# Rescheduling in the attention phase: value copies, bf16 head copies, score-bound matmuls and row transposes

A Trainium2 kernel in raw Bass, reviewed for correctness before it was run.

## The reference

~~~python
import numpy as np
import jax
import jax.numpy as jnp
def _softmax(x, axis=-1):
    return jax.nn.softmax(x, axis=axis)
def _gelu(x):
    return jax.nn.gelu(x, approximate=True)
def _silu(x):
    return jax.nn.silu(x)
def _sigmoid(x):
    return jax.nn.sigmoid(x)
def _layernorm(x, axis=-1, eps=1e-05):
    m = jnp.mean(x, axis=axis, keepdims=True)
    v = jnp.var(x, axis=axis, keepdims=True)
    return (x - m) / jnp.sqrt(v + eps)
def _scatter_add(tgt, idx, src, axis=0):
    return tgt.at[idx].add(src)
def _segment_sum(src, seg, n):
    return jax.ops.segment_sum(src, seg, n)
kernel_name = 'mk_early_fusion_d1_tok_img2048_r4_0b6e7c'
def setup_inputs(seed: int=0):
    np.random.seed(seed)
    _w = jnp.asarray
    def _rec_inputs():
        import jax
        import jax.numpy as jnp
        _rk = jax.random.key(seed)
        x = -0.00340659 + 1.00146 * jax.random.normal(jax.random.fold_in(_rk, 1), (8, 256, 64, 2), jnp.float32)
        txt = 0.000411298 + 0.588087 * jax.random.normal(jax.random.fold_in(_rk, 2), (8, 128, 512), jnp.float32)
        return (x, txt)
    x, txt = _rec_inputs()
    def _L0_tok_setup():
        import jax, jax.numpy as jnp
        import numpy as np
        CH, H, N, N_SSM, SEQ_L = (1, 256, 64, 256, 512)
        def _kernel(C_ri, log_dt, B_ri, inv_A_real, A_imag, L):
            C = C_ri[..., 0] + 1j * C_ri[..., 1]
            B = B_ri[..., 0] + 1j * B_ri[..., 1]
            A = -jnp.exp(inv_A_real) + 1j * A_imag
            rep = log_dt.shape[0] // inv_A_real.shape[0]
            B = jnp.tile(B, (rep, 1))
            A = jnp.tile(A, (rep, 1))
            dt = jnp.exp(log_dt)
            dtA = A * dt[:, None]
            Ct = B[None] * C / (1.0 - dtA / 2) * dt[:, None]
            dA = (1.0 + dtA / 2) / (1.0 - dtA / 2)
            dA_log = jnp.log(dA)
            l = jnp.arange(L, dtype=jnp.float32)
            V = jnp.exp(dA_log[:, :, None] * l)
            K = 2.0 * jnp.einsum('chn,hnl->chl', Ct, V).real
            return K
        key = jax.random.key(seed)
        ks = jax.random.split(key, 5)
        return {'C_ri': jax.random.normal(ks[0], (CH, H, N, 2), dtype=jnp.float32), 'log_dt': jax.random.normal(ks[1], (H,), dtype=jnp.float32), 'B_ri': jax.random.normal(ks[2], (N_SSM, N, 2), dtype=jnp.float32), 'inv_A_real': jax.random.normal(ks[3], (N_SSM, N), dtype=jnp.float32), 'A_imag': jax.random.normal(ks[4], (N_SSM, N), dtype=jnp.float32), 'L': SEQ_L}
    _L0_tok_all = _L0_tok_setup()
    _L0_tok_in = {k: v for k, v in _L0_tok_all.items() if k in ('log_dt', 'B_ri', 'inv_A_real', 'A_imag')}
    del _L0_tok_all
    def _L0_attn_setup():
        import jax, jax.numpy as jnp
        import numpy as np
        B, S, H = (16, 128, 512)
        NH, NKV = (16, 4)
        HD = H // NH
        def _rope_tables(seq_len, dim, dtype):
            inv_freq = 1.0 / 10000.0 ** (jnp.arange(0, dim, 2, dtype=jnp.float32) / dim)
            t = jnp.arange(seq_len, dtype=jnp.float32)
            freqs = jnp.einsum('i,j->ij', t, inv_freq)
            emb = jnp.concatenate([freqs, freqs], axis=-1)
            cos = jnp.cos(emb)[None, None].astype(dtype)
            sin = jnp.sin(emb)[None, None].astype(dtype)
            return (cos, sin)
        def _rotate_half(x):
            x1, x2 = jnp.split(x, 2, axis=-1)
            return jnp.concatenate([-x2, x1], axis=-1)
        key = jax.random.key(seed)
        kx, kq, kk, kv, ko = jax.random.split(key, 5)
        x = jax.random.normal(kx, (B, S, H), dtype=jnp.float32)
        s = 0.02
        Wq = jax.random.normal(kq, (H, H), dtype=jnp.float32) * s
        Wk = jax.random.normal(kk, (NKV * HD, H), dtype=jnp.float32) * s
        Wv = jax.random.normal(kv, (NKV * HD, H), dtype=jnp.float32) * s
        Wo = jax.random.normal(ko, (H, H), dtype=jnp.float32) * s
        return {'x': x, 'Wq': Wq, 'Wk': Wk, 'Wv': Wv, 'Wo': Wo}
    _L0_attn_all = _L0_attn_setup()
    _L0_attn_in = {k: v for k, v in _L0_attn_all.items() if k in ('Wq', 'Wk', 'Wv', 'Wo')}
    del _L0_attn_all
    def _L0_ffn_setup():
        import jax, jax.numpy as jnp
        import numpy as np
        E, K, H, I = (64, 6, 512, 352)
        NS = 2
        IS = NS * I
        CAP = 64
        T_TOKENS = (1, 256)
        SCALE = 0.02
        def _moe_infer(x, gate_w, w_gate, w_up, w_down):
            T = x.shape[0]
            TK = T * K
            logits = x @ gate_w.T
            scores = jax.nn.softmax(logits, axis=-1)
            topk_w, topk_i = jax.lax.top_k(scores, K)
            flat_i = topk_i.reshape(-1)
            flat_w = topk_w.reshape(-1)
            token_ids = jnp.arange(TK, dtype=jnp.int32) // K
            order = jnp.argsort(flat_i)
            sorted_e = flat_i[order]
            counts = jnp.bincount(flat_i, length=E)
            starts = jnp.concatenate([jnp.zeros((1,), counts.dtype), jnp.cumsum(counts)[:-1]])
            pos_sorted = jnp.arange(TK) - starts[sorted_e]
            pos = jnp.zeros((TK,), jnp.int32).at[order].set(pos_sorted.astype(jnp.int32))
            valid = pos < CAP
            slot = jnp.where(valid, pos, CAP)
            buf = jnp.zeros((E, CAP + 1, H), x.dtype).at[flat_i, slot].set(x[token_ids])
            g = jnp.einsum('ech,ehi->eci', buf, w_gate)
            u = jnp.einsum('ech,ehi->eci', buf, w_up)
            y = jnp.einsum('eci,eih->ech', jax.nn.silu(g) * u, w_down)
            out_slots = y[flat_i, slot] * (flat_w * valid)[:, None]
            return out_slots.reshape(T, K, H).sum(axis=1)
        key = jax.random.key(seed)
        ks = jax.random.split(key, 8)
        f32 = jnp.float32
        return {'hidden_states': jax.random.normal(ks[0], (*T_TOKENS, H), f32), 'gate_w': jax.random.normal(ks[1], (E, H), f32) * SCALE, 'w_gate': jax.random.normal(ks[2], (E, H, I), f32) * SCALE, 'w_up': jax.random.normal(ks[3], (E, H, I), f32) * SCALE, 'w_down': jax.random.normal(ks[4], (E, I, H), f32) * SCALE, 'sw_gate': jax.random.normal(ks[5], (H, IS), f32) * SCALE, 'sw_up': jax.random.normal(ks[6], (H, IS), f32) * SCALE, 'sw_down': jax.random.normal(ks[7], (IS, H), f32) * SCALE}
    _L0_ffn_all = _L0_ffn_setup()
    _L0_ffn_in = {k: v for k, v in _L0_ffn_all.items() if k in ('gate_w', 'w_gate', 'w_up', 'w_down', 'sw_gate', 'sw_up', 'sw_down')}
    del _L0_ffn_all
    return {'x': x, 'txt': txt, 'L0_tok_log_dt': _L0_tok_in['log_dt'], 'L0_tok_B_ri': _L0_tok_in['B_ri'], 'L0_tok_inv_A_real': _L0_tok_in['inv_A_real'], 'L0_tok_A_imag': _L0_tok_in['A_imag'], 'L0_attn_Wq': _L0_attn_in['Wq'], 'L0_attn_Wk': _L0_attn_in['Wk'], 'L0_attn_Wv': _L0_attn_in['Wv'], 'L0_attn_Wo': _L0_attn_in['Wo'], 'L0_ffn_gate_w': _L0_ffn_in['gate_w'], 'L0_ffn_w_gate': _L0_ffn_in['w_gate'], 'L0_ffn_w_up': _L0_ffn_in['w_up'], 'L0_ffn_w_down': _L0_ffn_in['w_down'], 'L0_ffn_sw_gate': _L0_ffn_in['sw_gate'], 'L0_ffn_sw_up': _L0_ffn_in['sw_up'], 'L0_ffn_sw_down': _L0_ffn_in['sw_down']}
def reference(x, txt, L0_tok_log_dt, L0_tok_B_ri, L0_tok_inv_A_real, L0_tok_A_imag, L0_attn_Wq, L0_attn_Wk, L0_attn_Wv, L0_attn_Wo, L0_ffn_gate_w, L0_ffn_w_gate, L0_ffn_w_up, L0_ffn_w_down, L0_ffn_sw_gate, L0_ffn_sw_up, L0_ffn_sw_down):
    import jax
    import jax.numpy as jnp
    def _L0_tok_ref(C_ri, log_dt, B_ri, inv_A_real, A_imag, L):
        import jax, jax.numpy as jnp
        import numpy as np
        CH, H, N, N_SSM, SEQ_L = (1, 256, 64, 256, 512)
        def _kernel(C_ri, log_dt, B_ri, inv_A_real, A_imag, L):
            C = C_ri[..., 0] + 1j * C_ri[..., 1]
            B = B_ri[..., 0] + 1j * B_ri[..., 1]
            A = -jnp.exp(inv_A_real) + 1j * A_imag
            rep = log_dt.shape[0] // inv_A_real.shape[0]
            B = jnp.tile(B, (rep, 1))
            A = jnp.tile(A, (rep, 1))
            dt = jnp.exp(log_dt)
            dtA = A * dt[:, None]
            Ct = B[None] * C / (1.0 - dtA / 2) * dt[:, None]
            dA = (1.0 + dtA / 2) / (1.0 - dtA / 2)
            dA_log = jnp.log(dA)
            l = jnp.arange(L, dtype=jnp.float32)
            V = jnp.exp(dA_log[:, :, None] * l)
            K = 2.0 * jnp.einsum('chn,hnl->chl', Ct, V).real
            return K
        return _kernel(C_ri, log_dt, B_ri, inv_A_real, A_imag, L)
    def _L0_attn_ref(x, Wq, Wk, Wv, Wo):
        import jax, jax.numpy as jnp
        import numpy as np
        B, S, H = (16, 128, 512)
        NH, NKV = (16, 4)
        HD = H // NH
        def _rope_tables(seq_len, dim, dtype):
            inv_freq = 1.0 / 10000.0 ** (jnp.arange(0, dim, 2, dtype=jnp.float32) / dim)
            t = jnp.arange(seq_len, dtype=jnp.float32)
            freqs = jnp.einsum('i,j->ij', t, inv_freq)
            emb = jnp.concatenate([freqs, freqs], axis=-1)
            cos = jnp.cos(emb)[None, None].astype(dtype)
            sin = jnp.sin(emb)[None, None].astype(dtype)
            return (cos, sin)
        def _rotate_half(x):
            x1, x2 = jnp.split(x, 2, axis=-1)
            return jnp.concatenate([-x2, x1], axis=-1)
        b, s, _ = x.shape
        scaling = HD ** (-0.5)
        q = jnp.einsum('bsh,oh->bso', x, Wq).reshape(b, s, NH, HD).transpose(0, 2, 1, 3)
        k = jnp.einsum('bsh,oh->bso', x, Wk).reshape(b, s, NKV, HD).transpose(0, 2, 1, 3)
        v = jnp.einsum('bsh,oh->bso', x, Wv).reshape(b, s, NKV, HD).transpose(0, 2, 1, 3)
        cos, sin = _rope_tables(s, HD, x.dtype)
        q = q * cos + _rotate_half(q) * sin
        k = k * cos + _rotate_half(k) * sin
        rep = NH // NKV
        k = jnp.repeat(k, rep, axis=1)
        v = jnp.repeat(v, rep, axis=1)
        scores = jnp.einsum('bhqd,bhkd->bhqk', q, k) * scaling
        attn = jax.nn.softmax(scores, axis=-1)
        out = jnp.einsum('bhqk,bhkd->bhqd', attn, v)
        out = out.transpose(0, 2, 1, 3).reshape(b, s, H)
        return jnp.einsum('bsh,oh->bso', out, Wo)
    def _L0_ffn_ref(hidden_states, gate_w, w_gate, w_up, w_down, sw_gate, sw_up, sw_down):
        import jax, jax.numpy as jnp
        import numpy as np
        E, K, H, I = (64, 6, 512, 352)
        NS = 2
        IS = NS * I
        CAP = 64
        T_TOKENS = (1, 256)
        SCALE = 0.02
        def _moe_infer(x, gate_w, w_gate, w_up, w_down):
            T = x.shape[0]
            TK = T * K
            logits = x @ gate_w.T
            scores = jax.nn.softmax(logits, axis=-1)
            topk_w, topk_i = jax.lax.top_k(scores, K)
            flat_i = topk_i.reshape(-1)
            flat_w = topk_w.reshape(-1)
            token_ids = jnp.arange(TK, dtype=jnp.int32) // K
            order = jnp.argsort(flat_i)
            sorted_e = flat_i[order]
            counts = jnp.bincount(flat_i, length=E)
            starts = jnp.concatenate([jnp.zeros((1,), counts.dtype), jnp.cumsum(counts)[:-1]])
            pos_sorted = jnp.arange(TK) - starts[sorted_e]
            pos = jnp.zeros((TK,), jnp.int32).at[order].set(pos_sorted.astype(jnp.int32))
            valid = pos < CAP
            slot = jnp.where(valid, pos, CAP)
            buf = jnp.zeros((E, CAP + 1, H), x.dtype).at[flat_i, slot].set(x[token_ids])
            g = jnp.einsum('ech,ehi->eci', buf, w_gate)
            u = jnp.einsum('ech,ehi->eci', buf, w_up)
            y = jnp.einsum('eci,eih->ech', jax.nn.silu(g) * u, w_down)
            out_slots = y[flat_i, slot] * (flat_w * valid)[:, None]
            return out_slots.reshape(T, K, H).sum(axis=1)
        orig_shape = hidden_states.shape
        x = hidden_states.reshape(-1, orig_shape[-1])
        y = _moe_infer(x, gate_w, w_gate, w_up, w_down).reshape(orig_shape)
        shared = jax.nn.silu(hidden_states @ sw_gate) * (hidden_states @ sw_up) @ sw_down
        return y + shared
    h = _L0_tok_ref(x, L0_tok_log_dt, L0_tok_B_ri, L0_tok_inv_A_real, L0_tok_A_imag, 512)
    h = jnp.concatenate([h, txt], axis=1)
    h = h + _L0_attn_ref(_layernorm(h, axis=-1), L0_attn_Wq, L0_attn_Wk, L0_attn_Wv, L0_attn_Wo)
    h = h + _L0_ffn_ref(_layernorm(h, axis=-1), L0_ffn_gate_w, L0_ffn_w_gate, L0_ffn_w_up, L0_ffn_w_down, L0_ffn_sw_gate, L0_ffn_sw_up, L0_ffn_sw_down)
    return h
_drawn_inputs = setup_inputs
def setup_inputs(seed=0):
    import zlib
    import numpy as np
    out = dict(_drawn_inputs(seed))
    spreads = {}
    factors = {'L0_attn_Wq': 7.508,
     'L0_attn_Wk': 7.078,
     'L0_attn_Wv': 4.386,
     'L0_attn_Wo': 4.374,
     'L0_ffn_gate_w': 8.0,
     'L0_ffn_w_gate': 8.0,
     'L0_ffn_w_up': 8.0,
     'L0_ffn_w_down': 8.0,
     'L0_ffn_sw_gate': 8.0,
     'L0_ffn_sw_up': 8.0,
     'L0_ffn_sw_down': 8.0}
    for name, (base, spread) in spreads.items():
        noise = np.random.default_rng([zlib.crc32(name.encode()), seed]).standard_normal(out[name].shape)
        drawn = base * np.exp(spread * noise) if base else spread * noise
        out[name] = jnp.asarray(drawn.astype(out[name].dtype))
    for name, factor in factors.items():
        out[name] = (out[name] * factor).astype(out[name].dtype)
    return out
~~~

## The kernel before

This version passed the check below.

Parts that the change does not touch are left out, as marked.

~~~python
from contextlib import ExitStack
import numpy as np
import concourse.bass as bass
from concourse import mybir
F32 = mybir.dt.float32
F32R = mybir.dt.float32r
BF16 = mybir.dt.bfloat16
U32 = mybir.dt.uint32
ALU = mybir.AluOpType
ACT = mybir.ActivationFunctionType
AX = mybir.AxisListType
P = 128
WxT_SIZE = 6144
ARENA = 28544
LATE = 10752
EARLY = 2
SHARED_UNITS = 15
class Arena:
    def __init__(self, nc, name, tensor, base):
        self.nc, self.name, self.tensor, self.base, self.views = nc, name, tensor, base, 0
    def view(self, offset, dims, dtype):
        assert offset + int(np.prod(dims)) <= self.tensor.shape[1]
# ... lines 23 to 63 left out
class Late:
    def __init__(self, arena, KC, D, E, SEQ, CAP, I):
        self.arena = arena
        IC = (I + P - 1) // P
# ... lines 68 to 85 left out
def load_down(sp, place, w_down, p, done):
    I = w_down.shape[1]
# ... lines 88 to 92 left out
def state_space_phase(nc, x, log_dt, B_ri, inv_A_real, A_imag, ident_in, h_dram, bulk, arena, late,
                      Wq, Wk, Wv, Wo, gate_w, WxT, WoT, gwT):
    CH, H, N, _ = x.shape
    NA, STEP = h_dram.shape[1], h_dram.shape[3]
    HALF = H // 2
    CHUNK = 16
    NCHUNK = HALF // CHUNK
    QCH = 2 * CHUNK
    CA = CH * NA
    with ExitStack() as ctx:
        def sb(name, shape, dt=F32):
            return ctx.enter_context(nc.sbuf_tensor(name, shape, dt))
        def ps(name, shape, dt=F32):
            return ctx.enter_context(nc.psum_tensor(name, shape, dt))
        def sem(name):
            return ctx.enter_context(nc.semaphore(name))
        C = sb("ss_C", [P, CH, 2, N, 2])
# ... lines 110 to 127 left out
        E = part(late.arena, 4096 + 2 * HALF * NA, [2, CH, HALF])
# ... lines 129 to 136 left out
        D = Wq.shape[1]
        KC = D // P
        NE = gate_w.shape[0]
        weights = [(wm, o) for wm in (Wq, Wk, Wv, Wo) for o in range(wm.shape[0] // P)]
        NW = len(weights)
        NX = NW - Wo.shape[0] // P
# ... lines 143 to 173 left out
        HPB = 512 // STEP
        NBANK = CHUNK // HPB
# ... lines 176 to 239 left out
        def _(dve):
# ... lines 241 to 245 left out
            V = nc.vector
# ... lines 247 to 367 left out
        def _(pool):
            G = nc.gpsimd
# ... lines 370 to 375 left out
        def _(pe):
            T = nc.tensor
# ... lines 378 to 415 left out
def shape_constants(B, SEQ, E, CAP):
    HD = 32
    NT = SEQ // P
# ... lines 419 to 443 left out
def attention_phase(nc, h_dram, txt, tabs, WxT, WoT, gwT, acc, xrow, x2T_dram, slot_table, consts, bulk,
# ... lines 445 to 447 left out
    D = NA * STEP
    SEQ = S0 + txt.shape[1]
    NT = SEQ // P
    KC = D // P
    NH, NKV, HD = 16, 4, 32
    REP = NH // NKV
    NTILE = REP + 1
    E, TOPK, CAP = 64, 6, 64
    SPLIT = 3 * HD
    QR = SPLIT + 1
    NSLOT = E * CAP
    RING = 2 * REP
    EPS = 1e-5
    with ExitStack() as ctx:
        def sb(name, shape, dt=F32):
            return ctx.enter_context(nc.sbuf_tensor(name, shape, dt))
        def sem(name):
            return ctx.enter_context(nc.semaphore("at_" + name))
# ... lines 466 to 484 left out
        oTs = part(late.arena, 4096, [2, KC, SEQ], F32R)
        r1 = part(arena, 10752, [NT, NTILE, P])
        r2 = part(arena, 12672, [2, NTILE, P])
        qhi = part(arena, 13952, [NTILE, SEQ], F32R)
        qlo = part(arena, 15872, [NTILE, SEQ], F32R)
        qb = part(late.arena, 7168, [NTILE, SEQ], BF16)
        vv = part(arena, 27008, [3, NT, NKV * HD])
        QT = part(arena, 17792, [NH + NKV, SEQ], F32R)[0:QR]
        maxes = part(late.arena, 8128, [2, NT, HD])
        mrow = part(late.arena, 8320, [2, NT, HD])
        PT = bulk[:].rearrange("p (r t q) -> p r t q", r=RING, t=NT)
# ... lines 496 to 525 left out
        ps = ctx.enter_context(nc.psum_tensor("at_ps", [P, 8, 512], F32))
        consts_in, consts_ok, ones_ok, table_set = sem("consts_in"), sem("consts_ok"), sem("ones_ok"), sem("table_set")
        a_in, var_ready, rstd_ready, xn_ready = sem("a_in"), sem("var_ready"), sem("rstd_ready"), sem("xn_ready")
        x_turned, xhi_ready, xlo_ready = sem("x_turned"), sem("xhi_ready"), sem("xlo_ready")
        q_ready, kv_ready, rope_q, rope_k = sem("q_ready"), sem("kv_ready"), sem("rope_q"), sem("rope_k")
        rope_add, v_copied = sem("rope_add"), sem("v_copied")
        heads_turned, qhi_ready, qlo_ready, qb_ready = sem("heads_turned"), sem("qhi_ready"), sem("qlo_ready"), sem("qb_ready")
        stacked = [sem(f"stacked{i}") for i in range(2)]
        raw_scores, max_ready = sem("raw_scores"), sem("max_ready")
# ... lines 535 to 549 left out
        pads_in, table_in, carried = sem("pads_in"), sem("table_in"), sem("carried")
        x2_in, x2hi_ready, x2lo_ready = sem("x2_in"), sem("x2hi_ready"), sem("x2lo_ready")
        s_gate_done, s_up_done, s_down_done = sem("s_gate_done"), sem("s_up_done"), sem("s_down_done")
        s_silu_done, s_mult_done = sem("s_silu_done"), sem("s_mult_done")
        s_hi_done, s_lo_done, so_ready = sem("s_hi_done"), sem("s_lo_done"), sem("so_ready")
        block = ctx.enter_context(nc.Block())
        SC, SW = shared.SC, shared.SW
        w_gate, w_up, w_down, sw_gate, sw_up, sw_down = experts
        pair_gu, pair_d = pair_places(bulk, KC, w_gate.shape[2], (w_gate.shape[2] + P - 1) // P, D)
        def piece(n):
            if n < 2 * KC:
                g, k = n // KC, n % KC
                return shared.gu_raw[:, 1, g, k, :], shared.gu[:, 0, g, k, :], shared.gu[:, 1, g, k, :]
            c = n - 2 * KC
            return shared.d_raw[0:SW[c], 1, c, :], shared.d[0:SW[c], 0, c, :], shared.d[0:SW[c], 1, c, :]
        PIECES = 2 * KC + SC
        PIECE_SLOT = {5 + n: (n,) for n in range(8)}
        def gate_bank(i, c):
            return (5, 3)[(i + c) % 2]
        def out_bank(s):
            return (2, 5, 2)[s]
        def wide(t):
            return t[:, :].rearrange("p (a e) -> p a e", a=1).to_broadcast([P, NT, E])
        UNITS = NH * NT
        HALF_UNITS = UNITS // 2
        RAW_FROM = NH // 2
        PER_SLOT = UNITS // (NH - RAW_FROM)
        Q_SLOT = {1: 0, 2: 1, 4: 2}
        KV_SLOT = {2: 0, 3: 1, 5: 2}
        OUT_FIRST = {9: 0, 10: 2, 12: 5, 13: 7, 14: 8, 15: 10}
        OUT_SECOND = {9: 1, 10: 3, 11: 4, 12: 6, 14: 9, 15: 11}
        RESIDUAL_SLOT = {11: 0, 14: 1}
        VALUE_STEPS = {0: (0, 1), 1: (2, 3), 2: (4,), 3: (5,)}
        TURN_SLOT = {2: (0, 1), 3: (2, 3)}
        DIVIDED = {0: (-4, -3), 1: (-2,), 5: (-1,)}
        DIVIDE_STEPS = 3
        STACK = 16 * (2 * 6 + P // HD)
        def unit(u):
            half, v = u // HALF_UNITS, u % HALF_UNITS
            return half, v // 2 % NT, v // (2 * NT), 2 * half + v % 2
        def flags(b):
            return tuple(0 <= b - k < B for k in range(-1, 4))
        ITERATIONS = range(-1, B)
        SCATTERS = NT * TOPK
        SCATTERED_LAST = 10
        @block.sync
        def _(sp):
            for dst, src in ((ident, ident_in), (cos, cos_in), (sin, sin_in), (upf, upper_in),
                             (tokf[:], tok_in), (iota[:], slot_in[0]), (slot0[:], slot_in[1])):
                sp.dma_start(dst, src).then_inc(consts_in, 16)
            sp.wait_ge(ones_ok, 1)
            sp.dma_start(xrow[B * SEQ:B * SEQ + CAP, :], x2_rows[0:CAP, 0, :]).then_inc(pads_in, 16)
            sp.dma_start(acc[B * SEQ:B * SEQ + CAP, :], x2_rows[0:CAP, 0, 0:D]).then_inc(pads_in, 16)
            def rows_in(dst, b, done):
                for s in range(S0 // P):
                    sp.dma_start(dst[:, s, :].rearrange("p (a d) -> p a d", a=NA),
                                 h_dram[b, :, s * P:(s + 1) * P, :].rearrange("a p d -> p a d")).then_inc(done, 16)
                sp.dma_start(dst[:, S0 // P:NT, :], txt[b].rearrange("(s p) d -> p s d", p=P)).then_inc(done, 16)
            def stack(half):
                for g in (2 * half, 2 * half + 1):
                    rows = slice(HD * g, HD * (g + 1))
                    heads = slice(REP * g, REP * (g + 1))
                    for n, part in enumerate((qhi, qlo, qhi)):
                        sp.dma_start(QT[HD * n:HD * (n + 1), heads, :].bitcast(F32),
                                     part[rows, 0:REP, :].bitcast(F32)).then_inc(stacked[half], 16)
                    for n, part in enumerate((qhi, qhi, qlo)):
                        sp.dma_start(QT[HD * n:HD * (n + 1), NH + g, :].bitcast(F32),
                                     part[rows, REP, :].bitcast(F32)).then_inc(stacked[half], 16)
            def stack_max(half):
                heads = slice(half * NH // 2, (half + 1) * NH // 2)
                for j in range(P // HD):
                    sp.dma_start(QT[SPLIT:QR, heads, :].rearrange("p h (s j q) -> p h s j q", s=NT, q=HD)[:, :, :, j, :]
                                 .bitcast(F32), mrow[HD * j:HD * j + NH // 2, half, :, :]).then_inc(stacked[half], 16)
            def load_shared_weights():
                for done, count in ((q_ready, NT), (kv_ready, NT), (heads_turned, NTILE), (qb_ready, NTILE),
                                    (stacked[0], STACK), (stacked[1], STACK)):
                    sp.wait_ge(done, count * B)
# ... lines 627 to 645 left out
            for b in ITERATIONS:
                nxt, main, prev, prev2, prev3 = flags(b)
                a, c, d, e = b + 1, b - 1, b - 2, b - 3
                if main:
                    wait(sp, scores_ready, NH * b)
                    stack(1)
                    sp.wait_ge(mrow_ready, 2 * b + 2)
                    stack_max(1)
                if nxt and a + 1 < B:
                    sp.wait_ge(x_turned, KC * (a + 1))
                    rows_in(xn, a + 1, a_in)
# ... lines 657 to 660 left out
                if b == B - 1:
                    load_shared_weights()
                if prev2:
                    store_turned(d)
                    store_rows(d)
                if nxt:
                    sp.wait_ge(qhi_ready, NTILE * (a + 1))
                    sp.wait_ge(qlo_ready, NTILE * (a + 1))
                    wait(sp, scores_ready, NH * b + NH // 2)
                    stack(0)
                if nxt:
                    sp.wait_ge(mrow_ready, 2 * a + 1)
                    stack_max(0)
# ... lines 674 to 705 left out
        def _(pe):
            T = nc.tensor
            pe.wait_ge(consts_in, 16 * 7)
            pe.wait_ge(consts_ok, 1)
            pe.wait_ge(ones_ok, 1)
            def product(out, xs, x_cols, ws, w_cols, steps=range(3 * KC)):
                for n in steps:
                    k, (xa, wa) = n // 3, ((0, 0), (0, 1), (1, 0))[n % 3]
                    m = T.matmul(out, xs[:, xa, k, x_cols], ws[:, wa, k, w_cols], start=(n == 0),
                                 stop=(n == 3 * KC - 1))
                return m
            def scores(b, h):
                if h in (0, NH // 2):
                    pe.wait_ge(stacked[2 * h // NH], STACK * (b + 1))
                wait(pe, probs_ready, NH * b + h)
                for kt in range(NT):
                    m = T.matmul(ps[:, kt, 0:SEQ], QT[:, NH + h // REP, kt * P:(kt + 1) * P], QT[:, h, :],
                                 start=True, stop=True)
                m.then_inc(scores_ready, 1)
            def values(G, q):
                if not 0 <= G < NKV * B:
                    return
                b, g = G // NKV, G % NKV
                kt, sums = q % NT, 1 - q // NT
                if q == 0:
                    pe.wait_ge(probs_ready, REP * (G + 1))
                    wait(pe, divide_step, DIVIDE_STEPS * (G - 1) + 1 if G else 0)
                if q == NT:
                    pe.wait_ge(v_copied, NT * (b + 1))
                    wait(pe, o_ready, G)
                for j in range(REP):
                    w = ones[:, :] if sums else vv[:, b % 3, kt, HD * g:HD * (g + 1)]
                    m = T.matmul(ps[HD * j:HD * (j + 1), 3 + sums, 0:SEQ], w, PT[:, (REP * G + j) % RING, kt, :],
                                 start=(kt == 0), stop=(kt == NT - 1))
                if q == NT - 1:
                    m.then_inc(sums_done, 1)
                if q == 2 * NT - 1:
                    m.then_inc(pv_done, 1)
            def raw(a, u):
                half, s, r, g = unit(u)
                if u < 2:
                    pe.wait_ge(qb_ready, NTILE * (a + 1))
                    pe.wait_ge(qlo_ready, NTILE * (a + 1))
                wait(pe, max_ready, UNITS * a + u - 1)
                rows = slice(HD * g, HD * (g + 1))
                T.matmul(ps[:, 5 + u % 2, 0:SEQ], qb[rows, r, s * P:(s + 1) * P], qb[rows, REP, :],
                         start=True, stop=True).then_inc(raw_scores, 1)
            def turn_x(a, k):
                if k == 0:
                    pe.wait_ge(xn_ready, NT * (a + 1))
                    wait(pe, max_ready, UNITS * a)
                if k >= 2:
                    pe.wait_ge(xlo_ready, KC * a + k - 1)
                for s in range(NT):
                    m = T.transpose(ps[:, 5 + k % 2, s * P:(s + 1) * P], xn[:, s, k * P:(k + 1) * P], ident)
                m.then_inc(x_turned, 1)
            def project_q(a, s):
                pe.wait_ge(xhi_ready, KC * (a + 1))
                pe.wait_ge(xlo_ready, KC * (a + 1))
                wait(pe, rope_q, NT * a + s)
                product(ps[:, 5, 0:NH * HD], xT, slice(s * P, (s + 1) * P), WxT, slice(0, NH * HD)).then_inc(q_ready, 1)
            def project_kv(a, s):
                wait(pe, rope_k, NT * a + s)
                wait(pe, v_copied, NT * a + s)
                product(ps[:, 6, 0:2 * NKV * HD], xT, slice(s * P, (s + 1) * P), WxT,
                        slice(NH * HD, (NH + 2 * NKV) * HD)).then_inc(kv_ready, 1)
            def turn_heads(a, i):
                r = (REP, 0, 1, 2, 3)[i]
                if i == 0:
                    pe.wait_ge(rope_q, NT * (a + 1))
                    pe.wait_ge(rope_add, NT * (a + 1))
                    pe.wait_ge(v_copied, NT * (a + 1))
                if i >= 3:
                    pe.wait_ge(qlo_ready, NTILE * a + i - 2)
                if i == 2:
                    wait(pe, pos_read, a - 2)
                for s in range(NT):
                    m = T.transpose(ps[:, 5 + i % 3, s * P:(s + 1) * P], r1[:, s, r, :], ident)
                m.then_inc(heads_turned, 1)
            def project_out(c, i, bank=7):
# ... lines 786 to 795 left out
                if piece == 3:
                    m.then_inc(proj_done, 1)
            def turn_x2(c, k, banks=(7,)):
                n = len(banks)
                if k == 0:
# ... lines 801 to 821 left out
            def shared_unit(u):
                i, j = divmod(u, SHARED_UNITS)
                if j < 2 * SC:
                    c, g = divmod(j, 2)
                    N = SC * i + c
                    if u == 0:
                        pe.wait_ge(w_lo, 2 * KC)
                        pe.wait_ge(max_ready, UNITS * B)
                    if j == 0:
                        pe.wait_ge(x2hi_ready, i + 1)
                        pe.wait_ge(x2lo_ready, i + 1)
                    if u == 2:
                        pe.wait_ge(o_ready, NKV * B)
                    if j == 2:
                        wait(pe, so_ready, NT * (i - 1) + 2 if i else 0)
                    wait(pe, (s_silu_done, s_mult_done)[g], N - 1)
                    shared.into_hidden(T, ps[0:SW[c], gate_bank(i, c) + g, 0:SEQ], c, g)\
                        .then_inc((s_gate_done, s_up_done)[g], 1)
                    return
                s = j - 2 * SC
                if s == 0:
                    pe.wait_ge(s_hi_done, SC * (i + 1))
                    pe.wait_ge(s_lo_done, SC * (i + 1))
                    pe.wait_ge(w_lo, PIECES)
                    pe.wait_ge(h2_ready, NT * B)
                    wait(pe, so_ready, NT * i)
                if s == 2:
                    pe.wait_ge(so_ready, NT * i + 1)
                shared.out_of_hidden(T, ps[:, out_bank(s), :], s).then_inc(s_down_done, 1)
            for b in ITERATIONS:
                nxt, main, prev, prev2, prev3 = flags(b)
                a, c, d, e = b + 1, b - 1, b - 2, b - 3
                for n in range(NH):
                    G, steps = NKV * b + n // REP - 1, VALUE_STEPS[n % REP]
                    units = range(PER_SLOT * (n - RAW_FROM), PER_SLOT * (n - RAW_FROM + 1)) if nxt and n >= RAW_FROM else ()
                    if main:
                        scores(b, n)
                    if prev2 and n in TURN_SLOT:
                        turn_x2(d, TURN_SLOT[n][0])
                    for u in units[0:2]:
                        raw(a, u)
                    if nxt and n == 0:
                        turn_x(a, 0)
                        turn_x(a, 1)
                    if nxt and n == 7:
                        turn_heads(a, 0)
                        turn_heads(a, 1)
                        turn_heads(a, 2)
                    for q in steps[0:1]:
                        values(G, q)
                    if prev2 and n == 4:
                        logits(d)
                    if prev2 and n == 6:
                        places(d)
                    for u in units[2:4]:
                        raw(a, u)
                    if prev and n in OUT_FIRST:
                        project_out(c, OUT_FIRST[n])
                    if nxt and n == 0:
                        turn_x(a, 2)
                        turn_x(a, 3)
                    for q in steps[1:2]:
                        values(G, q)
                    if nxt and n in KV_SLOT:
                        project_kv(a, KV_SLOT[n])
                    if nxt and n in Q_SLOT:
                        project_q(a, Q_SLOT[n])
                    if nxt and n == 7:
                        turn_heads(a, 3)
                        turn_heads(a, 4)
                    if prev2 and n in TURN_SLOT:
                        turn_x2(d, TURN_SLOT[n][1])
                    for u in units[4:]:
                        raw(a, u)
                    if prev and n in OUT_SECOND:
                        project_out(c, OUT_SECOND[n])
            for q in range(2 * NT):
                values(NKV * B - 1, q)
            shared_unit(0)
            for k in range(NT):
                for i in range(4 * k, 4 * k + 4):
                    project_out(B - 1, i, k)
                turn_x2(B - 2, k)
            shared_unit(1)
            turn_x2(B - 2, 3)
            shared_unit(2)
            logits(B - 2)
            shared_unit(3)
            shared_unit(4)
            turn_x2(B - 1, 0, (0, 1))
            turn_x2(B - 1, 1, (0, 1))
            shared_unit(5)
            places(B - 2)
            turn_x2(B - 1, 2, (0, 1))
            turn_x2(B - 1, 3, (0, 1))
            shared_unit(6)
            logits(B - 1, 0)
            for u in range(7, 10):
                shared_unit(u)
            places(B - 1)
            for u in range(10, SHARED_UNITS * EARLY):
                shared_unit(u)
        @block.scalar
        def _(act):
            A = nc.scalar
# ... lines 927 to 932 left out
            def exponentials(b, n):
                N = NH * b + n
# ... lines 935 to 939 left out
            def bf16_heads(a, i):
                r = (REP, 0, 1, 2, 3)[i]
                act.wait_ge(qhi_ready, NTILE * a + i + 1)
                A.activation(qb[:, r, :], qhi[:, r, :].bitcast(F32), ACT.Copy).then_inc(qb_ready, 1)
            def x2_copied(d, k, bank=7):
                act.wait_ge(x2_turned, KC * d + k + 1)
# ... lines 946 to 960 left out
                if d == B - 1:
                    act.wait_ge(pv_done, NKV * B)
                else:
                    act.wait_ge(pads_in, 32)
                    wait(act, x2_stored, 16 * d)
                for s in range(NT):
                    A.activation(x2_of(d)[:, s, 0:D], hr[:, s, :], ACT.Identity, bias=shift2[:, s:s + 1],
                                 scale=rstd2[:, s:s + 1]).then_inc(x2_ready, 1)
            def shared_rows_hi(i):
                act.wait_ge(x2_in, 16 * (i + 1))
                A.activation(shared.x2[:, 0], shared.x2_raw[:, 1], ACT.Copy).then_inc(x2hi_ready, 1)
            def silu_shared(i, c):
                n = SC * i + c
                act.wait_ge(s_gate_done, n + 1)
                wait(act, s_mult_done, n)
                A.activation(shared.sil[0:SW[c], :], ps[0:SW[c], gate_bank(i, c), 0:SEQ], ACT.Silu)\
                    .then_inc(s_silu_done, 1)
            def hi_shared(i, c):
                act.wait_ge(s_mult_done, SC * i + c + 1)
                if c == 0:
                    wait(act, s_down_done, NT * i)
                A.activation(shared.h[0:SW[c], 0, c, :], shared.sh[0:SW[c], c % 2, :], ACT.Copy).then_inc(s_hi_done, 1)
            def out_hi(G):
                act.wait_ge(o_ready, G + 1)
                wait(act, proj_done, NT * (G // NKV))
                A.activation(oTs[:, 0, G % NKV, :], oT[:, G % NKV, :], ACT.Copy).then_inc(ohi_ready, 1)
            def weights_hi(m):
                raw, hi, lo = piece(m)
                act.wait_ge(w_staged[min(m // KC, 2)], 16 * SC if m >= 2 * KC else 16)
                A.activation(hi, raw, ACT.Copy).then_inc(w_hi, 1)
            for s in range(NT):
                normalised(0, s)
            for b in ITERATIONS:
                nxt, main, prev, prev2, prev3 = flags(b)
                a, c, d, e = b + 1, b - 1, b - 2, b - 3
                for n in range(NH):
                    if nxt and n - 1 in KV_SLOT:
                        s = KV_SLOT[n - 1]
                        act.wait_ge(kv_ready, NT * a + s + 1)
                        act.wait_ge(rope_k, NT * a + s + 1)
                        if s == 0:
                            wait(act, pv_done, NKV * (a - 2))
                        A.activation(vv[:, a % 3, s, :], ps[:, 6, P:2 * P], ACT.Copy).then_inc(v_copied, 1)
                    if main:
                        exponentials(b, n)
                    if nxt and n == 0:
                        for k in range(KC):
                            act.wait_ge(x_turned, KC * a + k + 1)
                            A.activation(xT[:, 0, k, :], ps[:, 5 + k % 2, 0:SEQ], ACT.Copy).then_inc(xhi_ready, 1)
                    if prev2 and n == 4:
                        logits_copied(d)
                    if prev2 and n in TURN_SLOT:
                        x2_copied(d, TURN_SLOT[n][0])
                    if prev2 and n in TURN_SLOT:
                        x2_copied(d, TURN_SLOT[n][1])
                    for k in DIVIDED.get(n, ()):
                        if 0 <= NKV * b + k < NKV * B:
                            out_hi(NKV * b + k)
                    if nxt and n == 7:
                        for i in range(NTILE):
                            act.wait_ge(heads_turned, NTILE * a + i + 1)
                            if i == 0 and a >= 1:
                                act.wait_ge(stacked[1], STACK * a)
                            A.activation(qhi[:, (REP, 0, 1, 2, 3)[i], :], ps[:, 5 + i % 3, 0:SEQ], ACT.Copy)\
                                .then_inc(qhi_ready, 1)
                            if i >= 1:
                                bf16_heads(a, i - 1)
                        bf16_heads(a, NTILE - 1)
                    if prev2 and n == 5:
                        gate_exponentials(d)
                    if prev2 and n == 1:
                        normalised2(d)
                    if nxt and a + 1 < B and n >= NH - NT:
                        normalised(a + 1, n - (NH - NT))
                    if b == B - 1:
                        for m in PIECE_SLOT.get(n, ()):
                            weights_hi(m)
                        if n == 14:
                            shared_rows_hi(0)
            for G in range(NKV * B - 4, NKV * B - 1):
                out_hi(G)
            normalised2(B - 2)
            out_hi(NKV * B - 1)
            for k in range(NT):
                x2_copied(B - 2, k)
            silu_shared(0, 0)
            x2_copied(B - 2, 3)
            hi_shared(0, 0)
            normalised2(B - 1)
            silu_shared(0, 1)
            logits_copied(B - 2)
            hi_shared(0, 1)
            gate_exponentials(B - 2)
            silu_shared(0, 2)
            x2_copied(B - 1, 0, 0)
            x2_copied(B - 1, 1, 1)
            hi_shared(0, 2)
            weights_hi(2 * KC)
            weights_hi(2 * KC + 1)
            x2_copied(B - 1, 2, 0)
            x2_copied(B - 1, 3, 1)
            silu_shared(0, 3)
            logits_copied(B - 1, 0)
            hi_shared(0, 3)
# ... lines 1065 to 1077 left out
        def _(dve):
            V = nc.vector
# ... lines 1080 to 1108 left out
            def rope(a, s, bank, heads, ready, used):
# ... lines 1110 to 1112 left out
                if a >= 1:
                    dve.wait_ge(heads_turned, NTILE * a)
                x = ps[:, bank, 0:heads * HD].rearrange("p (g r d) -> p g r d", g=NKV, d=HD)
                tiles = slice(0, REP) if heads == NH else slice(REP, NTILE)
                o1 = r1[:, s, tiles, :].rearrange("p r (g d) -> p g r d", g=NKV)
                o2 = r2[:, s % 2, tiles, :].rearrange("p r (g d) -> p g r d", g=NKV)
# ... lines 1119 to 1126 left out
            def q_lo(a, i):
                r = (REP, 0, 1, 2, 3)[i]
                dve.wait_ge(qhi_ready, NTILE * a + i + 1)
                V.tensor_tensor(qlo[:, r, :], ps[:, 5 + i % 3, 0:SEQ], qhi[:, r, :].bitcast(F32), ALU.subtract)\
                    .then_inc(qlo_ready, 1)
# ... lines 1132 to 1228 left out
            for b in ITERATIONS:
                nxt, main, prev, prev2, prev3 = flags(b)
                a, c, d, e = b + 1, b - 1, b - 2, b - 3
                for n in range(NH):
                    units = range(PER_SLOT * (n - RAW_FROM), PER_SLOT * (n - RAW_FROM + 1)) if nxt and n >= RAW_FROM else ()
                    for u in units[0:2]:
                        row_maximum(a, u)
                    if n % REP == 0:
                        divide(NKV * b + n // REP - 2)
                    if prev and n in RESIDUAL_SLOT:
                        residual(c, RESIDUAL_SLOT[n])
                    if nxt and a + 1 < B and n == 4:
                        statistics(a + 1)
                    if nxt and n == 0:
                        for k in range(KC):
                            x_lo(a, k)
                    if prev2 and n == 0:
                        residual(d, NT - 1)
                        statistics2(d)
                    if prev3 and n == 1:
                        slots(e)
                    if nxt and n - 1 in KV_SLOT:
                        rope(a, KV_SLOT[n - 1], 6, NKV, kv_ready, rope_k)
                    if nxt and n - 1 in Q_SLOT:
                        rope(a, Q_SLOT[n - 1], 5, NH, q_ready, rope_q)
                    if nxt and n == 7:
                        for i in range(NTILE):
                            q_lo(a, i)
                    if prev2:
                        routing(d, n)
                    for u in units[2:4]:
# ... lines 1260 to 1262 left out
                    for u in units[4:]:
                        row_maximum(a, u)
                    if nxt and n in (NH * 3 // 4 - 1, NH - 1):
                        max_row(a, (n - RAW_FROM) // REP)
                    if b == B - 1:
# ... lines 1268 to 1334 left out
        def _(pool):
            G = nc.gpsimd
# ... lines 1337 to 1344 left out
            def rope_sum(a, s):
                pool.wait_ge(rope_q, NT * a + s + 1)
                pool.wait_ge(rope_k, NT * a + s + 1)
                G.tensor_tensor(r1[:, s], r1[:, s], r2[:, s % 2], ALU.add).then_inc(rope_add, 1)
            def out_lo(N):
# ... lines 1350 to 1383 left out
            for b in ITERATIONS:
                nxt, main, prev, prev2, prev3 = flags(b)
                a, c, d, e = b + 1, b - 1, b - 2, b - 3
                for n in range(NH):
                    for k in DIVIDED.get(n, ()):
                        if 0 <= NKV * b + k < NKV * B:
                            out_lo(NKV * b + k)
                    if nxt and n - 1 in KV_SLOT:
                        rope_sum(a, KV_SLOT[n - 1])
                    if nxt and a + 1 < B and n == 4:
                        inverse_deviation(a + 1)
                    if prev2 and n == 7:
                        places(d)
                    if prev2 and n == 0:
                        inverse_deviation2(d)
                    if prev3 and b < B - 1 and n >= 7:
# ... lines 1400 to 1424 left out
def shared_chunks(IS):
    SC = (IS + P - 1) // P
    SW = [IS // SC + (1 if c < IS % SC else 0) for c in range(SC)]
    return SC, SW, [sum(SW[:c]) for c in range(SC)]
def experts_phase(nc, acc, xrow, x2T_dram, slot_table, w_gate, w_up, w_down, bulk, shared, staged, added,
                  late, rows_in, staged1):
    E, D, I = w_gate.shape
    NSEQ, _, KC, SEQ = x2T_dram.shape
    CAP = slot_table.shape[0] // E
    T = NSEQ * SEQ
    NT = SEQ // P
    PAIRS = E // 2
    IC = (I + P - 1) // P
    IW = [min(P, I - c * P) for c in range(IC)]
    SC, SW = shared.SC, shared.SW
    GAPS = 3
    AHEAD = 1
    UNITS = SHARED_UNITS * (NSEQ - EARLY)
# ... lines 1443 to 1459 left out
    with ExitStack() as ctx:
        def sb(name, shape, dt=F32):
            return ctx.enter_context(nc.sbuf_tensor(name, shape, dt))
        def sem(name):
            return ctx.enter_context(nc.semaphore(name))
# ... lines 1465 to 1475 left out
        ps = ctx.enter_context(nc.psum_tensor("mo_ps", [P, 8, 512], F32))
# ... lines 1477 to 1520 left out
        def _(pe):
            M = nc.tensor
# ... lines 1523 to 1585 left out
        def _(act):
            A = nc.scalar
# ... lines 1588 to 1623 left out
        def _(dve):
            V = nc.vector
# ... lines 1626 to 1697 left out
        def _(pool):
            G = nc.gpsimd
# ... lines 1700 to 1731 left out
_INS = ['x', 'txt', 'L0_tok_log_dt', 'L0_tok_B_ri', 'L0_tok_inv_A_real', 'L0_tok_A_imag',
        'L0_attn_Wq', 'L0_attn_Wk', 'L0_attn_Wv', 'L0_attn_Wo', 'L0_ffn_gate_w',
        'L0_ffn_w_gate', 'L0_ffn_w_up', 'L0_ffn_w_down', 'L0_ffn_sw_gate', 'L0_ffn_sw_up', 'L0_ffn_sw_down']
def build(nc, a, out):
    B, S0, _, _ = a["x"].shape
    S1, D = a["txt"].shape[1:]
    SEQ = S0 + S1
    E = a["L0_ffn_gate_w"].shape[0]
    CAP = out.shape[0] - B * SEQ
    KC = D // P
    STEP = 64
    h = nc.dram_tensor("tokens_h", (B, D // STEP, S0, STEP), F32).ap()
    xrow = nc.dram_tensor("rows_scores", (B * SEQ + CAP, D + E), F32).ap()
    x2T = nc.dram_tensor("rows_turned", (B, P, KC, SEQ), F32).ap()
    table = nc.dram_tensor("slot_table", (E * CAP, 1), U32).ap()
    shared = [a["L0_ffn_sw_" + w] for w in ("gate", "up", "down")]
    with ExitStack() as outer:
        bulk = outer.enter_context(nc.sbuf_tensor("bulk", [P, 2 * 4 * (SEQ // P) * SEQ], F32))
        start = nc.sbuf_base
        assert start % 32 == 0
        arena = Arena(nc, "arena", outer.enter_context(nc.sbuf_tensor("arena", [P, ARENA], F32)), start)
        start = nc.sbuf_base
        assert start % 32 == 0
        late = Late(Arena(nc, "late", outer.enter_context(nc.sbuf_tensor("late", [P, LATE], F32)), start),
                    KC, D, E, SEQ, CAP, a["L0_ffn_w_gate"].shape[2])
        rows_in = [outer.enter_context(nc.semaphore(f"rows_in{i}")) for i in range(3)]
        staged1 = outer.enter_context(nc.semaphore("staged1"))
        staged = outer.enter_context(nc.semaphore("staged"))
        added = [outer.enter_context(nc.semaphore(f"added{i}")) for i in range(2)]
        experts = [a["L0_ffn_w_" + w] for w in ("gate", "up", "down")]
        places = Shared(arena, D, shared[0].shape[1], SEQ)
        with ExitStack() as ctx:
            NX = sum(a["L0_attn_W" + w].shape[0] for w in "qkv")
# ... lines 1765 to 1767 left out
            gwT = ctx.enter_context(nc.sbuf_tensor("gwT", [P, KC, E], F32))
# ... lines 1769 to 1775 left out
def kernel(**inputs):
# ... lines 1777 to 1780 left out
    SEQ = S0 + inputs["txt"].shape[1]
    D = inputs["txt"].shape[2]
    CAP = 64
# ... lines 1784 to 1786 left out
    aps = {name[3:]: nc.dram_tensor(name, a.shape, mybir.dt.from_np(a.dtype), kind="ExternalInput").ap()
           for name, a in arrays.items()}
    out = nc.dram_tensor("out_rows", (B * SEQ + CAP, D), F32, kind="ExternalOutput").ap()
# ... lines 1790 to 1793 left out
~~~

## The change

The change shortens ScalarE's critical path in the pipelined attention loop. The softmax exponentials of a slot now run before the value copy, and that copy starts as soon as its projection is complete. Three of the five bf16 head copies leave the crowded slot 7 for slots 8 to 10, and the raw score matmuls wait for each head tile only when they reach it. TensorE issues the first transpose of slot 2 after the key and value projection, so that the projection is not held behind it.

~~~diff
--- before.py
+++ after.py
@@ -582,8 +582,9 @@
         VALUE_STEPS = {0: (0, 1), 1: (2, 3), 2: (4,), 3: (5,)}
         TURN_SLOT = {2: (0, 1), 3: (2, 3)}
         DIVIDED = {0: (-4, -3), 1: (-2,), 5: (-1,)}
         DIVIDE_STEPS = 3
+        BF16_SLOT = {8: 2, 9: 3, 10: 4}
         STACK = 16 * (2 * 6 + P // HD)
         def unit(u):
             half, v = u // HALF_UNITS, u % HALF_UNITS
             return half, v // 2 % NT, v // (2 * NT), 2 * half + v % 2
@@ -742,10 +743,11 @@
                 if q == 2 * NT - 1:
                     m.then_inc(pv_done, 1)
             def raw(a, u):
                 half, s, r, g = unit(u)
+                if u % (2 * NT) == 0 and half == 0:
+                    pe.wait_ge(qb_ready, NTILE * a + 2 + r)
                 if u < 2:
-                    pe.wait_ge(qb_ready, NTILE * (a + 1))
                     pe.wait_ge(qlo_ready, NTILE * (a + 1))
                 wait(pe, max_ready, UNITS * a + u - 1)
                 rows = slice(HD * g, HD * (g + 1))
                 T.matmul(ps[:, 5 + u % 2, 0:SEQ], qb[rows, r, s * P:(s + 1) * P], qb[rows, REP, :],
@@ -855,9 +857,9 @@
                     G, steps = NKV * b + n // REP - 1, VALUE_STEPS[n % REP]
                     units = range(PER_SLOT * (n - RAW_FROM), PER_SLOT * (n - RAW_FROM + 1)) if nxt and n >= RAW_FROM else ()
                     if main:
                         scores(b, n)
-                    if prev2 and n in TURN_SLOT:
+                    if prev2 and n == 3:
                         turn_x2(d, TURN_SLOT[n][0])
                     for u in units[0:2]:
                         raw(a, u)
                     if nxt and n == 0:
@@ -883,8 +885,10 @@
                     for q in steps[1:2]:
                         values(G, q)
                     if nxt and n in KV_SLOT:
                         project_kv(a, KV_SLOT[n])
+                    if prev2 and n == 2:
+                        turn_x2(d, TURN_SLOT[n][0])
                     if nxt and n in Q_SLOT:
                         project_q(a, Q_SLOT[n])
                     if nxt and n == 7:
                         turn_heads(a, 3)
@@ -993,17 +997,18 @@
             for b in ITERATIONS:
                 nxt, main, prev, prev2, prev3 = flags(b)
                 a, c, d, e = b + 1, b - 1, b - 2, b - 3
                 for n in range(NH):
+                    if main:
+                        exponentials(b, n)
                     if nxt and n - 1 in KV_SLOT:
                         s = KV_SLOT[n - 1]
                         act.wait_ge(kv_ready, NT * a + s + 1)
-                        act.wait_ge(rope_k, NT * a + s + 1)
                         if s == 0:
                             wait(act, pv_done, NKV * (a - 2))
                         A.activation(vv[:, a % 3, s, :], ps[:, 6, P:2 * P], ACT.Copy).then_inc(v_copied, 1)
-                    if main:
-                        exponentials(b, n)
+                    if nxt and n in BF16_SLOT:
+                        bf16_heads(a, BF16_SLOT[n])
                     if nxt and n == 0:
                         for k in range(KC):
                             act.wait_ge(x_turned, KC * a + k + 1)
                             A.activation(xT[:, 0, k, :], ps[:, 5 + k % 2, 0:SEQ], ACT.Copy).then_inc(xhi_ready, 1)
@@ -1022,11 +1027,10 @@
                             if i == 0 and a >= 1:
                                 act.wait_ge(stacked[1], STACK * a)
                             A.activation(qhi[:, (REP, 0, 1, 2, 3)[i], :], ps[:, 5 + i % 3, 0:SEQ], ACT.Copy)\
                                 .then_inc(qhi_ready, 1)
-                            if i >= 1:
+                            if i in (1, 2):
                                 bf16_heads(a, i - 1)
-                        bf16_heads(a, NTILE - 1)
                     if prev2 and n == 5:
                         gate_exponentials(d)
                     if prev2 and n == 1:
                         normalised2(d)
~~~

## The check

The check is the build for the chip, then a run in the instruction-level simulator with its race detector on. The run must end, and the outputs must be finite and agree with the reference within bounds. The ways it can end:

A. it passes
B. a data race: two accesses to the same memory (SBUF, PSUM or DRAM) that nothing orders, a PSUM bank conflict among them
C. a semaphore race: a wait that different increments can meet, or an increment or clear that is not ordered with a wait and can change what the wait sees
D. deadlock or hang: instructions wait on each other for ever, whether the build finds the cycle, the simulator stops, or the run times out
E. NaN or inf turns up in an output or on the way
F. wrong values: finite, but they differ from the reference by more than the check allows
G. a read of memory that was never written or still holds another tile's data, or an access out of bounds
H. the build refuses the kernel: no space, an operand or instruction that the hardware rules do not allow, or a check of the builder such as low-precision accumulation
I. the chip stops the program with an error

## The review, before the run

NT = 3, NTILE = 5, UNITS = 48, HALF_UNITS = 24, PER_SLOT = 6, RAW_FROM = 8.

**PSUM bank 6, keys and values (highest risk).** `project_kv` writes `ps[:, 6, 0:2 * NKV * HD]`, which is 256 columns of one bank on all partitions. It has two readers. VectorE's `rope(a, KV_SLOT[n - 1], 6, NKV, kv_ready, rope_k)` reads columns 0 to 127. ScalarE's `A.activation(vv[:, a % 3, s, :], ps[:, 6, P:2 * P], ACT.Copy)` reads columns 128 to 255.

Before, `act.wait_ge(rope_k, NT * a + s + 1)` put ScalarE's read after VectorE's. The columns are disjoint and no data passes between the two readers, so bank separation is the only visible purpose of that wait. The change deletes it.

Both readers now start from `kv_ready`. VectorE cannot be waiting for this copy's `v_copied`. The old code had ScalarE waiting for `rope_k`, so the reverse wait would have deadlocked, and `rope` is unchanged.

Putting `exponentials(b, n)` first does not replace the edge, because it depends on `scores_ready` and not on the rope. At b = -1 `main` is false and no exponential runs at all, so at n = 3, 4 and 6 only `kv_ready` gates ScalarE.

The Trainium skill's page "PSUM — Partial Sum Buffer" states that two engines on one bank and quadrant collide even at different columns, and that ScalarE and VectorE reads collide with each other. The other visible handoffs are ordered: `q_lo` waits `qhi_ready`, and the third and later transposes of `turn_x` wait `xlo_ready`. The remaining doubt is whether the detector counts two reads.

**Bank 6 rewrites.** `project_kv` still waits for both `rope_k` and `v_copied`. `turn_heads` waits for `rope_add`, which Pool increments after waiting for `rope_k`, and for `v_copied`. No TensorE write can overtake either reader.

**qb counts.** ScalarE issues i = 0, 1 in slot 7 and i = 2, 3, 4 in slots 8, 9, 10. That is five increments per `a`, in order. `raw` waits at u = 0, 6, 12, 18 for `NTILE * a + 2 + r`, with r = 0 to 3. Tile i = 0 is `REP` and tile i = r + 1 is head `r`, so the counts are exact. The second half (u ≥ 24) finds all five tiles written. Safe.

**qb and qhi reuse.** The next overwrite of `qb` follows `heads_turned`, which TensorE signals after the previous `raw` matmuls. The later reads of `qhi` are on ScalarE; each increments `qb_ready`, which `raw` waits for ahead of the `heads_turned` that ScalarE's next write follows. `load_shared_weights` still waits for `qb_ready` at 5·B. Safe.

**Banks 5 and 6 before raw.** `qlo_ready` at `NTILE * (a + 1)` is kept for u < 2, so the head tiles have been read out. Safe.

**Deadlock, bf16 copies.** Raw in slot 9 needs tile 2, which ScalarE issues after `exponentials(b, 8)`. That needs `scores(b, 8)`, issued before slot 8's raw units. Slots 10 and 11 follow the same pattern. No cycle.

**Deadlock, value copies.** In slot 3 `project_kv(a, 1)` waits for the copy of s = 0, which follows `exponentials(b, 3)`. `scores(b, 3)` is earlier on TensorE. Slots 5 and 7 work the same way.

**turn_x2 move.** Slot 2 is now `project_kv(a, 0)`, `turn_x2(d, 0)`, `project_q(a, 1)`, `turn_x2(d, 1)`. ScalarE's `x2_copied(d, 0)` needs no later TensorE work, and the order of bank 7 users is unchanged. Slot 3 is unchanged.

**vv ring.** `wait(act, pv_done, NKV * (a - 2))` still covers the buffer last used by a - 3, and consumers still wait for `v_copied`. Safe.

**Numerics, shapes, space.** No operand, dtype or allocation changes.

The place that deserves the least trust is the value copy without its `rope_k` wait.

A 0.29, B 0.64, C 0.01, D 0.03, E 0.003, F 0.01, G 0.007, H 0.005, I 0.005.

Forecast: B.

## The result

The version failed with a data race.

~~~text
PsumBankConflict: PSUM bank conflict (core 0): Activation READ(at_ps) and the earlier DVE READ(at_ps) both use PSUM bank 6, partitions 0-31, and nothing orders them: the earlier instruction is DVE instruction #196 and engine Activation is only synchronized with DVE instructions through #190. Two engines may not access one 2048-byte PSUM bank within the same 32-partition quadrant at the same time, reads included and whether or not their bytes overlap (here partitions 0-127 on DVE and 0-127 on Activation): the bank is one single-ported RAM per partition and the hardware does not arbitrate. On trn2 the NEFF runs to completion and NRT reports TRAINIUM_NC_ERROR_TYPE_PSUM_COLLISION (NRT_EXEC_COMPLETED_WITH_ERR, code 1004), a colliding read can return corrupted data and a colliding Activation or DVE write is mostly dropped; measured for every pairing of a PE write, an Activation read or write and a DVE read or write in one block, clean across quadrants and across banks. Order the two with a semaphore wait, or put them on different banks. (neuron-cc's scheduler fences such pairs, in a pass concourse does not run; Tile serializes the accesses to each PSUM bank.)
Prior Instruction I-7591 : DVE TensorTensor out=[dt.float32@arena_view19_1650_set+528:[[1280, 128], [32, 4], [1, 16]]] in=[dt.float32@at_ps_set+3072:[[4096, 128], [32, 4], [1, 16]], dt.float32@late_view12_1645_set+16:[[96, 128], [0, 4], [1, 16]]] op=AluOpType.mult  update:S[at_rope_k]++1
Current Instruction I-6476 : ACT Activation wait:S[at_kv_ready]>=1 out=[dt.float32@arena_view22_1654_set:[[1152, 128], [1, 128]]] in=[dt.float32@at_ps_set+3200:[[4096, 128], [1, 128]], 0, 1, 0] func=ActivationFunctionType.Copy  update:S[at_v_copied]++1
~~~

## The repair

A later version passed the same check. Against the failing version:

~~~diff
--- before.py
+++ after.py
@@ -997,18 +997,19 @@
             for b in ITERATIONS:
                 nxt, main, prev, prev2, prev3 = flags(b)
                 a, c, d, e = b + 1, b - 1, b - 2, b - 3
                 for n in range(NH):
                     if main:
                         exponentials(b, n)
                     if nxt and n - 1 in KV_SLOT:
                         s = KV_SLOT[n - 1]
                         act.wait_ge(kv_ready, NT * a + s + 1)
+                        act.wait_ge(rope_k, NT * a + s + 1)
                         if s == 0:
                             wait(act, pv_done, NKV * (a - 2))
                         A.activation(vv[:, a % 3, s, :], ps[:, 6, P:2 * P], ACT.Copy).then_inc(v_copied, 1)
                     if nxt and n in BF16_SLOT:
                         bf16_heads(a, BF16_SLOT[n])
                     if nxt and n == 0:
                         for k in range(KC):
                             act.wait_ge(x_turned, KC * a + k + 1)
                             A.activation(xT[:, 0, k, :], ps[:, 5 + k % 2, 0:SEQ], ACT.Copy).then_inc(xhi_ready, 1)
~~~

## Why

**The fault.** `project_kv` fills one PSUM bank with keys and values: `product(ps[:, 6, 0:2 * NKV * HD], ...)`, 256 columns of bank 6. Two engines read it. VectorE rotates the keys with `rope(a, KV_SLOT[n - 1], 6, NKV, kv_ready, rope_k)`. ScalarE copies the values with `A.activation(vv[:, a % 3, s, :], ps[:, 6, P:2 * P], ACT.Copy)`.

Before the change, ScalarE waited for `kv_ready` and then for `rope_k`. The second wait carried no data, because both instructions only read the bank and the copy uses nothing that the rotation writes. What it did was keep them apart in time. The change deletes `act.wait_ge(rope_k, NT * a + s + 1)`, so both engines may start as soon as `kv_ready` rises.

**The message, counted out.** A bank holds 512 fp32 columns, so bank 6 starts at element 3072.

- The VectorE operand is `at_ps_set+3072`, the start of the key half. The instruction ends with `update:S[at_rope_k]++1`, so it is the one that the deleted wait awaited.
- The ScalarE operand is `at_ps_set+3200`, which is 3072 + 128, the start of the value half. It carries `wait:S[at_kv_ready]>=1`.
- With `NT * a + s + 1` equal to 1, a = 0 and s = 0. This is the first value copy, at b = -1 and n = 3, since `KV_SLOT` maps 2 to 0.

At b = -1 `main` is false, so the `exponentials` call now placed first does not run and adds no ordering. ScalarE is known to follow VectorE only "through #190", and the key rotation's read named in the message is #196. The columns are disjoint, but the rule is per bank and 32-partition quadrant, reads included. Both operands cover partitions 0-127, so they share every quadrant; the message names 0-31.

**The repair.** It puts back the single line `act.wait_ge(rope_k, NT * a + s + 1)`. The signal rides on the VectorE instruction named in the message. The wait applies to every `a` and `s`, so every value copy is ordered after its key rotation.

The other direction was never open. The next `project_kv` waits for both `rope_k` and `v_copied`, so the next rotation in the bank comes after this copy.

This is a cure: the two reads cannot overlap once the wait is there. It also gives back part of what the change set out to gain, since the copy again waits for the rotation.

**What has nothing to do with it.** The repaired version passed with the rest of the change in place: `exponentials(b, n)` ahead of the copy, `BF16_SLOT`, the per-tile `qb_ready` wait in `raw`, and the moved `turn_x2`.

**Not settled.** The run stopped at the first conflict. Later copies lack the same direct wait, but no run shows whether each would be reported. Which instruction is #190 cannot be read from the printed code. Nothing shown times the versions.

## On a chip

It can do harm on a chip as well: the Trainium skill's page "PSUM — Partial Sum Buffer" reports that a ScalarE read overlapping a VectorE read in one bank and quadrant, disjoint columns included, raises `PSUM_COLLISION` (status 1004, the run still completing) and that colliding readers mostly get wrong data. The tool message names the same error and says that a colliding read can return corrupted data. Whether these two reads would overlap in time on silicon is not run; nothing in the failing version keeps them apart.

## The review in hindsight

The review forecast B and named the right line. The deciding step was to list both readers of bank 6 and ask what the deleted wait had been for: "The columns are disjoint and no data passes between the two readers, so bank separation is the only visible purpose of that wait."

It then tested a possible replacement, the reordered `exponentials`. It took that call to depend on `scores_ready`, in lines left out of the print, and saw that it does not run at b = -1, which is the trip the message reports.

The doubt it kept, "whether the detector counts two reads", held 0.29 for a pass. The bank rule it had just cited counts reads against reads, so that doubt concerned only the checker, and the checker enforces the rule.

Its clearance of the `qb_ready` counts, of the `turn_x2` move and, as to deadlock, of the reordered copy agrees with the repaired version, which kept all of them and passed.

## What to carry to other kernels

When a change deletes a wait that carries no data, ask whether it kept two engines off one PSUM bank. Compare operands by bank and 32-partition quadrant, not by columns, and count reads by two engines as a conflict. A neighbouring instruction replaces the wait only if its own semaphores lead back to the completion of the other engine's access, and only on trips where it runs; check the first, partly filled trip of a pipelined loop.
